# A change to a kernel

A Trainium2 kernel in raw Bass. Each change is traced through the code before it is run; then its result is given, and at the end why.

## The inputs

The reference program's inputs, by name, type and shape:

~~~text
L0_attn_x: float32 [1, 2048, 512]
L0_attn_w_qkv: float32 [512, 1536]
L0_attn_w_out: float32 [512, 512]
L0_attn_q_gain: float32 [16]
L0_ffn_gate_w: float32 [512, 8]
L0_ffn_w_gate: float32 [8, 512, 352]
L0_ffn_w_up: float32 [8, 512, 352]
L0_ffn_w_down: float32 [8, 352, 512]
L0_ffn_sw_gate: float32 [512, 704]
L0_ffn_sw_up: float32 [512, 704]
L0_ffn_sw_down: float32 [704, 512]
~~~

## The kernel

This version passes the check below. Parts that the changes do not touch are left out, as marked.

~~~python
from contextlib import ExitStack
import numpy as np
import concourse.bass as bass
import concourse.mybir as mybir
F32 = mybir.dt.float32
F32R = mybir.dt.float32r
BF16 = mybir.dt.bfloat16
I32 = mybir.dt.int32
U32 = mybir.dt.uint32
ALU = mybir.AluOpType
ACT = mybir.ActivationFunctionType
AX = mybir.AxisListType.X
P = 128
T, D = 2048, 512
NT, KC = T // P, D // P
HEADS, HD = 16, 32
HG = 4
NG = HEADS // HG
CH = 512
NC, TPC = T // CH, CH // P
E, TOPK, FH, FS = 8, 2, 352, 704
MAX_TILES = TOPK * T // P + E - 1
# ... lines 23 to 26 left out
STEP_AT = [0, 4, 12, 24, 40]
# ... lines 28 to 46 left out
         [0, 1, 2, 3, 5, 6, 4, 7, 11, 13, 12, 8, 10, 9, 14, 15]]
DIRECT = {0, 1, 2, 3, 4, 12, 16, 23, 24, 33, 37, 38, 39}
DIRECT_LAST = {0, 1, 2, 3, 5, 12, 13, 22, 24, 31, 32, 33, 38}
ADDING = [i for i in range(NC) if any(n not in DIRECT for n in range(STEP_AT[i], STEP_AT[i + 1]))]
# ... lines 51 to 62 stand in the diff
def first_added(g, i):
    return min(n for n in range(STEP_AT[i], STEP_AT[i + 1]) if n not in direct_of(g))
def work_at(table, slot, g):
    at, at_first = table
    if g == 0:
        for (c, part), n in at_first.items():
            if n == slot:
                yield 0, c, part
    else:
        for (c, part), n in at.items():
            if n == slot:
                yield g, c, part
    if g + 1 < NG:
        for (c, part), n in at.items():
            if n == slot - SLOTS:
                yield g + 1, c, part
PROJECT, NORMALISE, ROTATE = (PROJECT_AT, PROJECT_FIRST), (NORMALISE_AT, NORMALISE_FIRST), (ROTATE_AT, ROTATE_FIRST)
TURN, STACK = (TURN_AT, TURN_FIRST), (STACK_AT, STACK_FIRST)
def step_of(slot):
    i = max(n for n in range(NC) if STEP_AT[n] <= slot)
    return i, ORDER[i][slot - STEP_AT[i]]
def slot_of_key(i, j):
# ... lines 85 to 91 stand in the diff
            return ctx.enter_context(nc.semaphore(name))
        BASE = -(-nc.sbuf_base // 32) * 32
        TOP = 229344
        def at(name, offset, shape, dt):
            size = int(np.prod(shape[1:])) * (2 if dt == BF16 else 4)
            assert BASE + offset + size <= TOP, (name, offset, size)
# ... lines 98 to 111 stand in the diff
        qk = [qk_even, qk_odd]
        squares = at("squares", 180224, [P, 2, TPC, HG, HD], F32)
        squares_third = at("squares_third", 69632, [P, 2, TPC, HG, HD], F32)
        squares_second = at("squares_second", 196608, [P, 2, TPC, HG, HD], F32)
        rope_prod = at("rope_prod", 207360, [P, 2, 2, TPC, HG // 2, HD // 2], F32)
        wqkv_raw = at("wqkv_raw", 129024, [P, KC, 3 * P], F32)
# ... lines 118 to 121 left out
        cos = at("cos", 202752, [P, NC, TPC, HD // 2], F32)
        sin = at("sin", 204800, [P, NC, TPC, HD // 2], F32)
        ident = at("ident", 209408, [P, P], F32)
# ... lines 125 to 129 left out
        shift = at("shift", 210176, [P, HEADS // 2], F32)
        sq_sum = at("sq_sum", 210208, [P, 2, TPC, HG], F32)
        inv_norm = at("inv_norm", 210464, [P, 2, TPC, HG], F32)
        newton = at("newton", 210592, [P, 2, TPC, HG], F32)
        shift_now = at("shift_now", 212128, [P, 2], F32)
        inv_col = at("inv_col", 210720, [P, CH // 32], F32)
        scores = ctx.enter_context(nc.psum_tensor("scores", [P, 2, 2, CH], F32))
        bank = [ctx.enter_context(nc.psum_tensor(f"bank{n}", [P, CH], F32)) for n in range(4)]
        y_ps, sums_ps, qkv_ps, turn_ps = bank
        y_dram = nc.dram_tensor("y_scratch", [NG, P, T], F32, kind="Internal").ap()
        turn_dram = nc.dram_tensor("turn_scratch", [NC, 2, 2, P, CH], F32, kind="Internal").ap()
# ... lines 141 to 148 stand in the diff
        normed = sem("normed")
        q_products, k_products, q_roped, k_roped = sem("q_products"), sem("k_products"), sem("q_roped"), sem("k_roped")
        turned, turn_high, turn_low = sem("turned"), sem("turn_high"), sem("turn_low")
        turn_stored = [sem(f"turn_stored{n}") for n in range(2)]
# ... lines 153 to 159 left out
        x1T_h = at("x1T_h", 0, [P, KC, T], F32R)
        x1T_l = at("x1T_l", 32768, [P, KC, T], F32R)
        x1 = at("x1", 65536, [P, NT, D], F32)
        x_res = at("x_res", 193536, [P, 4, D], F32)
        rows = at("rows", 106496, [P, 4, D], F32)
        y_raw = at("y_raw", 114688, [P, 4, NG, P], F32)
        wo_l = at("wo_l", 122880, [P, NG, D], F32R)
        gw_raw = at("gw_raw", 131072, [P, KC, E], F32)
        gw_split = at("gw_split", 131200, [P, KC, 2 * E], F32R)
        part = at("part", 201728, [2 * E, 2, CH], F32)
        wo_raw = at("wo_raw", 176128, [P, NG, D], F32)
        wo_h = at("wo_h", 185344, [P, NG, D], F32R)
        y_h = at("y_h", 98304, [P, 2, NG, P], F32R)
        y_l = at("y_l", 102400, [P, 2, NG, P], F32R)
        y_first = [at(f"y_first{n}", 8192 * (n // 2) + 4096 + 2048 * (n % 2), [P, NG, P], F32) for n in range(TPC)]
        x_first = [at(f"x_first{n}", 16384 + 8192 * (n // 2) + 4096 + 2048 * (n % 2), [P, D], F32) for n in range(TPC)]
        GATE, UP, DOWN = 0, 2 * KC * FH, 4 * KC * FH
# ... lines 177 to 346 left out
        def load_x_row(sp, t):
            sp.dma_start(x_of(t), x_rows[t * P:(t + 1) * P, :]).then_inc(x_row_loaded[t % 8], 16)
        def load_piece(sp, lot, piece):
# ... lines 350 to 356 left out
            to, n = raw[:, start:], src.shape[1]
            if piece < 2:
                sp.dma_start(to[:, 0:KC * n].rearrange("p (k n) -> p k n", k=KC), src.rearrange("(k p) n -> p k n", p=P)).then_inc(ffn_loaded[piece], 16)
            else:
                sp.dma_start(to[:, 0:2 * D].rearrange("p (k n) -> p k n", k=2), src[0:2 * P].rearrange("(k p) n -> p k n", p=P)).then_inc(ffn_loaded[piece], 16)
                p0 = MIXED if lot == 0 else 0
                sp.dma_start(to[p0:p0 + src.shape[0] - 2 * P, 2 * D:3 * D], src[2 * P:]).then_inc(ffn_loaded[piece], 16)
        def tail_sync(sp):
            for n in range(2):
                sp.wait_ge(y_stored[n], 16 * NC * NG // 2)
            sp.wait_ge(y_ready, NC * NG)
            for t in range(TPC, 2 * TPC):
                load_x_row(sp, t)
            for t in range(2 * TPC, NT):
# ... lines 371 to 373 left out
                if t == 2 * TPC:
                    sp.wait_ge(sums_done, len(ADDING) * NG)
                    sp.wait_ge(wo_low, NG + 1)
# ... lines 377 to 412 left out
        def tail_tensor(pe):
            pe.wait_ge(wo_high, NG + 1)
            pe.wait_ge(wo_low, NG + 1)
            for t in range(NT):
# ... lines 417 to 420 left out
                for m, (ys, ws) in enumerate(((y_h, wo_h), (y_l, wo_h), (y_h, wo_l))):
                    for g in range(NG):
                        mm = nc.tensor.matmul(z_ps[t % 4], ys[:, t % 2, g, :], ws[:, g, :],
                                              start=(m == 0 and g == 0), stop=(m == 2 and g == NG - 1))
                mm.then_inc(projected, 1)
# ... lines 426 to 453 left out
        def pe_tile(pe, j, half, odd):
# ... lines 455 to 473 left out
            if has_last(j):
# ... lines 475 to 477 left out
                for k, (k0, kn) in enumerate(HC):
                    mm = nc.tensor.transpose(ht_ps[0:kn, k * P:(k + 1) * P], hidden[:, k0:k0 + kn], ident[:])
                mm.then_inc(hid_turned, 1)
# ... lines 481 to 487 left out
        def pe_tile_down(pe, j):
# ... lines 489 to 497 left out
            for m, (hs, low) in enumerate(((ht_h, 0), (ht_l, 0), (ht_h, 1))):
                for k, (k0, kn) in enumerate(HC):
                    mm = nc.tensor.matmul(out_tile[:], hs[0:kn, k, :], moving(slot_before, DOWN + (low * 3 + k) * D, D, kn),
                                          start=(m == 0 and k == 0), stop=(m == 2 and k == 2))
            mm.then_inc(tile_done, 1)
        def xt_of(i):
            return (xt_second_h, xt_second_l) if isinstance(i, int) and i == 1 else (xt_h, xt_l)
        def tile_product(to, slot, first, j):
            high, low_part = xt_of(j)
            for m, (xs, low) in enumerate(((high, 0), (low_part, 0), (high, 1))):
                for k in range(KC):
                    mm = nc.tensor.matmul(to[:, 0:FH], xs[:, k, :], moving(slot, first + (low * KC + k) * FH, FH),
                                          start=(m == 0 and k == 0), stop=(m == 2 and k == KC - 1))
            return mm
        def turn_x_tile(pe, i, half, odd):
# ... lines 513 to 521 left out
            for k in range(KC):
                mm = nc.tensor.transpose(xt_ps[:, k * P:(k + 1) * P], (x_second if second else x_tile[odd])[:, k * P:(k + 1) * P], ident[:])
            mm.then_inc(xs_turned, 1)
        def pe_turn_x1(pe, s):
# ... lines 526 to 528 left out
            for k in range(KC):
                mm = nc.tensor.transpose(x1T_ps[s % 2][:, k * P:(k + 1) * P], x1[:, s, k * P:(k + 1) * P], ident[:])
            mm.then_inc(x1_turned, 1)
        def pe_parts(pe, c):
# ... lines 533 to 536 left out
            for m, xs in enumerate((x1T_h, x1T_l)):
                for k in range(KC):
                    mm = nc.tensor.matmul(part_ps[0:2 * E, :], gw_split[:, k, :], xs[:, k, c * CH:(c + 1) * CH],
                                          start=(m == 0 and k == 0), stop=(m == 1 and k == KC - 1))
            mm.then_inc(part_done, 1)
        def pe_logits(pe, c):
            pe.wait_ge(part_copied, c + 1)
            for tt in range(TPC):
                t = TPC * c + tt
                mm = nc.tensor.transpose(logits_ps[:, 2 * E * t:2 * E * (t + 1)], part[:, c % 2, tt * P:(tt + 1) * P], ident[0:2 * E, 0:2 * E])
            mm.then_inc(logits_done, 1)
        def act_copy_parts(act, c):
# ... lines 549 to 551 left out
            nc.scalar.copy(part[:, c % 2], part_ps[0:2 * E, :]).then_inc(part_copied, 1)
        def moving(slot, first, n, rows_=P):
            return ffn_w[0:rows_, bass.ds(slot, 1), first:first + n].rearrange("p a n -> p (a n)")
        def pe_shared(pe, half):
# ... lines 556 to 559 left out
            for c in range(NC + 1):
                for hc, (p0, p1) in enumerate(shared_chunks(half)):
                    b = half * NC + c
                    if c < NC:
# ... lines 564 to 566 left out
                        for which in range(1 if p0 else 2):
                            if half == 1 and c == 0 and hc == 0:
                                pe.wait_ge(ffn_low, PIECES * (lot - 1) + which + 1)
                            for m, (xs, low) in enumerate(((x1T_h, 0), (x1T_l, 0), (x1T_h, 1))):
                                for k in range(KC):
                                    mm = nc.tensor.matmul(scores[:, which, n % 2, :], stationary(half, slot, which, low, k, hc),
                                                          xs[:, k, c * CH:(c + 1) * CH],
                                                          start=(m == 0 and k == 0), stop=(m == 2 and k == KC - 1))
                            mm.then_inc(gated, 2 if p0 else 1)
# ... lines 576 to 586 left out
                    if half == 1 and hc == 0 and c == 1:
                        pe.wait_ge(tile_copied, MAX_TILES)
# ... lines 589 to 605 left out
        def pe_shared_down(pe, half, slot, c, tt, parts):
# ... lines 607 to 612 left out
            for k in parts:
                k0, k1 = shared_chunks(half)[k]
                for m, (hs, low) in enumerate(((hid_h, 0), (hid_l, 0), (hid_h, 1))):
                    mm = nc.tensor.matmul(bank[n % 2][:], hs[k0:k1, k, tt * P:(tt + 1) * P], shared_down(half, slot, low, k),
                                          start=(m == 0 and k == 0), stop=(m == 2 and k == 2))
            if parts[-1] == 2:
                mm.then_inc(down_done, 1)
# ... lines 620 to 629 left out
        def act_split_y(act, t):
            act.wait_ge(y_loaded[t % 4], 16 * (t // 4 + 1))
            if t == 0:
                act.wait_ge(scores_ready, 2 * SLOTS * NG)
            if t >= 2:
                act.wait_ge(projected, t - 1)
            nc.scalar.copy(y_h[:, t % 2], y_of(t)).then_inc(y_high, 1)
        def tail_scalar(act):
            for t in range(NT + 2):
# ... lines 639 to 643 left out
                if t in LOT0_HIGH_AT:
                    piece = LOT0_HIGH_AT.index(t)
                    act.wait_ge(ffn_loaded[piece], 16 if piece < 2 else 32)
                    if piece == 0:
                        act.wait_ge(pv_done, SLOTS * NG)
# ... lines 649 to 665 left out
        def act_split_x(act, i, odd):
# ... lines 667 to 673 left out
            nc.scalar.copy(xt_of(i)[0][:], xt_ps.rearrange("p (k n) -> p k n", k=KC)).then_inc(xt_high, 1)
            if not isinstance(i, int) or i + 2 < MAX_TILES:
                act.dma_start(x_tile[odd][:], xs_dram[bass.ds((i + 2) * P, P), :]).then_inc(xs_loaded[odd], 16)
        def act_tile(act, j, half, odd):
# ... lines 678 to 682 left out
            if has_last(j):
# ... lines 684 to 687 left out
                nc.scalar.copy(ht_h[0:FH - 2 * P, 2], ht_ps[0:FH - 2 * P, 2 * P:3 * P]).then_inc(ht_high, 1)
            if has_next(j):
                act_split_x(act, j + 1, 1 - odd)
            if has_last(j):
# ... lines 692 to 694 left out
                nc.scalar.copy(y_tile[:, 1 - odd], out_tile[:]).then_inc(tile_copied, 1)
# ... lines 696 to 705 left out
        def act_shared(act, half):
            for c in range(NC):
                b = half * NC + c
                for hc, (p0, p1) in enumerate(shared_chunks(half)):
# ... lines 710 to 713 left out
                    if half == 1 and n == 3 * NC:
                        act.wait_ge(ht_low, MAX_TILES)
                        for i in range(2):
                            act.wait_ge(ys_stored[i], 16 * ((MAX_TILES + 1 - i) // 2))
                    nc.scalar.activation(silu[p0:p1, n % 2], scores[0:p1 - p0, 0, n % 2, :], ACT.Silu).then_inc(silu_done, 1)
# ... lines 719 to 723 left out
                    nc.scalar.copy(hid_h[p0:p1, hc], silu[p0:p1, n % 2]).then_inc(hid_high, 1)
# ... lines 725 to 771 left out
        def tail_vector(dve):
# ... lines 773 to 799 left out
            for i in range(TPC // 2, TPC):
                t = NT - TPC + i
                dve.wait_ge(last_powered, 1 if i < TPC - 1 else 2)
                nc.vector.tensor_scalar(x1[:, t], x1[:, t], moments[:, i, 0:1], last_rstd[:, i:i + 1],
                                        ALU.subtract, ALU.mult).then_inc(last_ready, 1)
# ... lines 805 to 815 left out
        def last_deviations(dve, tt):
# ... lines 817 to 823 left out
            part = slice(tiles[0], tiles[-1] + 1)
            nc.vector.tensor_scalar(last_var[:, part], moments[:, part, 1], LN_EPS, None, ALU.add).then_inc(last_steps, 1)
        def pool_last(pool, n):
            part = slice(0, TPC - 1) if n == 0 else slice(TPC - 1, TPC)
# ... lines 828 to 831 left out
        def dve_split_x(dve, i):
            dve.wait_ge(xt_high, i + 1)
            high, low = xt_of(i)
            nc.vector.tensor_tensor(low[:], xt_ps.rearrange("p (k n) -> p k n", k=KC), high[:].bitcast(F32),
                                    ALU.subtract).then_inc(xt_low, 1)
        def dve_tile(dve, j, half, odd):
            if has_last(j):
# ... lines 839 to 841 left out
                nc.vector.tensor_tensor(ht_l[0:FH - 2 * P, 2], ht_ps[0:FH - 2 * P, 2 * P:3 * P],
                                        ht_h[0:FH - 2 * P, 2].bitcast(F32), ALU.subtract).then_inc(ht_low, 1)
# ... lines 844 to 858 left out
        def dve_x1T(dve, s):
            dve.wait_ge(x1T_high, s + 1)
            nc.vector.tensor_tensor(x1T_l[:, :, s * P:(s + 1) * P],
                                    x1T_ps[s % 2].rearrange("p (k n) -> p k n", k=KC),
                                    x1T_h[:, :, s * P:(s + 1) * P].bitcast(F32), ALU.subtract).then_inc(x1T_low, 1)
        def dve_shared(dve, half):
            for c in range(NC):
                b = half * NC + c
                for hc, (p0, p1) in enumerate(shared_chunks(half)):
# ... lines 868 to 870 left out
                    nc.vector.tensor_tensor(silu[p0:p1, n % 2], silu[p0:p1, n % 2], scores[p0:p1, 0 if p0 else 1, n % 2, :], ALU.mult).then_inc(product_done, 1)
# ... lines 872 to 875 left out
                    nc.vector.tensor_tensor(hid_l[p0:p1, hc], silu[p0:p1, n % 2], hid_h[p0:p1, hc].bitcast(F32), ALU.subtract).then_inc(hid_low, 1)
# ... lines 877 to 1033 left out
        def pool_split_wo(pool, piece):
            if piece == 0:
                pool.wait_ge(wo_loaded, 32)
                for which in range(2):
                    pool.wait_ge(turn_stored[which], 32 * NC * NG)
# ... lines 1039 to 1046 left out
            nc.gpsimd.tensor_tensor(low, raw_part, high.bitcast(F32), ALU.subtract).then_inc(wo_low, 1)
        def tail_gpsimd(pool):
            for t in range(NT):
# ... lines 1050 to 1052 left out
                nc.gpsimd.tensor_tensor(y_l[:, t % 2], y_of(t), y_h[:, t % 2].bitcast(F32), ALU.subtract).then_inc(y_low, 1)
# ... lines 1054 to 1062 left out
            pool.wait_ge(zero_filled, 16 * MAX_TILES)
# ... lines 1064 to 1081 left out
            for lot in range(2, LOTS):
                if lot >= 3:
                    pool.wait_ge(tile_done, pool.value_load(start_int[0:1, lot - 2:lot - 1], min_val=1, max_val=MAX_TILES + 1))
                for piece in range(PIECES):
                    split_piece(pool, lot, piece)
            pool.wait_ge(tile_done, MAX_TILES + 1)
            for i in range(2):
                pool.wait_ge(ys_stored[i], 16 * ((MAX_TILES + 1 - i) // 2))
# ... lines 1090 to 1101 left out
        x_rows = x.rearrange("b s d -> (b s) d")
        block = ctx.enter_context(nc.Block())
        def later(g):
            return not isinstance(g, int) or g > 0
        def sums_before(g, i):
            return len(ADDING) * g + ADDING.index(i)
        def has_following(g):
            return not isinstance(g, int) or g + 1 < NG
        def each_group(engine, group):
            for g in range(NG):
                group(g)
        def added(g, slot):
            return (SLOTS - len(DIRECT) - len(ADDING)) * g + sum(n not in direct_of(g) and not is_first(g, n) for n in range(slot + 1))
        def is_first(g, slot):
# ... lines 1116 to 1139 stand in the diff
                if part == 0:
                    sp.wait_ge(zero_made, 1)
                sp.dma_start(rows.rearrange("r d -> (r d)").rearrange("(p m n) -> p m n", p=P, n=P),
                             zeros[:].unsqueeze(1).broadcast_to([P, D // P, P])).then_inc(zero_filled, 16)
            def store_turned(g, c, which):
# ... lines 1145 to 1147 left out
                sp.wait_ge(turn_low, n + 1)
                sp.dma_start(turn_dram[c, which, 1], turned_l[:, which].bitcast(F32)).then_inc(turn_stored[which], 16)
            def stack(g, c, which):
                C = NC * g + c
                stacked, to = ((q_stacked, q_stack[:, c % 2]), (k_stacked, k_stack[:, :, c * CH:(c + 1) * CH]))[which]
# ... lines 1153 to 1161 left out
                for s, part in enumerate(parts):
                    sp.dma_start(to[s * HD:(s + 1) * HD].bitcast(F32),
                                 turn_dram[c, which, part].rearrange("(h d) n -> d h n", d=HD)).then_inc(stacked, 16)
# ... lines 1165 to 1168 left out
            def group(g):
                for slot in range(SLOTS):
# ... lines 1171 to 1179 left out
                    if slot == LOAD_W_AT:
# ... lines 1181 to 1183 left out
                        else:
# ... lines 1185 to 1187 left out
                            sp.dma_start(wo_raw[:], w_out.rearrange("(g p) n -> p g n", p=P)).then_inc(wo_loaded, 16)
                            sp.dma_start(gw_raw[:], gate_w.rearrange("(k p) n -> p k n", p=P)).then_inc(wo_loaded, 16)
# ... lines 1190 to 1193 left out
                if not has_following(g):
                    sp.wait_ge(pv_done, SLOTS * NG)
# ... lines 1196 to 1200 left out
            for kind, n in OPENING:
                if kind == "t":
# ... lines 1203 to 1205 left out
            for g in range(NG):
                group(g)
            tail_sync(sp)
        def pe_project(g, c, tt):
# ... lines 1210 to 1217 stand in the diff
            tok = slice((TPC * c + tt) * P, (TPC * c + tt + 1) * P)
            for m, (xs, ws) in enumerate(((xT_h, wqkv_h), (xT_l, wqkv_h), (xT_h, wqkv_l))):
# ... lines 1220 to 1243 stand in the diff
                nc.tensor.wait_ge(k_roped, 2 * (C + 1))
            if later(g) or c or which:
                nc.tensor.wait_ge(turn_low, 2 * C + which)
            for tt in range(TPC):
                mm = nc.tensor.transpose(turn_ps[:, tt * P:(tt + 1) * P],
                                         qk[c % 2][:, which, tt].rearrange("p h d -> p (h d)"), ident[:])
            mm.then_inc(turned, 1)
        def pe_scores(g, slot):
# ... lines 1252 to 1255 left out
            if slot == first_diagonal(i):
                nc.tensor.wait_ge(k_stacked, 48 * (NC * g + i + 1))
            lo = max(0, (j - TPC * i) * P)
            for p in range(2):
# ... lines 1260 to 1267 stand in the diff
                    mm = nc.tensor.matmul(scores[:, p, hh, lo:CH], k_stack[0:3 * HD, h, j * P:(j + 1) * P],
                                          q_stack[0:3 * HD, i % 2, h, lo:CH], start=True, stop=not by_product)
                    if by_product:
                        mm = nc.tensor.matmul(scores[:, p, hh, lo:lo + P], ident_b[:], mask_b[:],
                                              start=False, stop=True)
                mm.then_inc(scores_ready, 1)
# ... lines 1274 to 1283 left out
        def pool_mask(g, slot):
# ... lines 1285 to 1288 left out
            nc.gpsimd.affine_select(out=block, in_=block, compare_op=ALU.is_ge, fill=0.0, base=0,
                                    pattern=[[0, HG], [1, P]], channel_multiplier=-1).then_inc(masked, 1)
        def pe_values(g, slot):
            i, j = step_of(slot)
            n, step = SLOTS * g + slot, NC * g + i
            if i in ADDING and slot == STEP_AT[i + 1] - 1:
                pe_sums(g, i)
            wait_exponents(nc.tensor, g, slot)
            if slot == STEP_AT[i] and (later(g) or i):
# ... lines 1298 to 1300 left out
            if slot in direct_of(g):
                first = min(direct_of(g) & set(range(STEP_AT[i], STEP_AT[i + 1]))) == slot
                if first and (later(g) or i):
                    nc.tensor.wait_ge(sums_read, step)
                for h in range(HG):
                    nc.tensor.matmul(sums_ps[HD * h:HD * (h + 1), lo:CH], ones[:], exponents(g, slot)[:, h, lo:CH],
                                     start=first, stop=(slot == last))
            for h in range(HG):
                mm = nc.tensor.matmul(y_ps[HD * h:HD * (h + 1), lo:CH],
                                      v_sb[:, j, HD * h:HD * (h + 1)], exponents(g, slot)[:, h, lo:CH],
                                      start=(slot == STEP_AT[i]), stop=(slot == last))
            mm.then_inc(pv_done, 1)
        def pe_sums(g, i):
            nc.tensor.wait_ge(sum_dve, added(g, STEP_AT[i + 1] - 1))
            for h in range(HG):
                mm = nc.tensor.matmul(sums_ps[HD * h:HD * (h + 1), :], ones[:], key_sum[:, h, :],
                                      start=False, stop=(STEP_AT[i + 1] - 1 not in direct_of(g)))
            mm.then_inc(sums_done, 1)
        @block.tensor
# ... lines 1320 to 1328 stand in the diff
            def group(g):
                for slot in range(SLOTS):
                    pe_scores(g, slot)
                    for work in work_at(PROJECT, slot, g):
# ... lines 1333 to 1341 stand in the diff
            pe_values(NG - 1, SLOTS - 1)
            tail_tensor(pe)
# ... lines 1344 to 1351 stand in the diff
            nc.scalar.wait_ge(qkv_done, n + 1)
            if tt == 0 and (later(g) or c >= 2):
                nc.scalar.wait_ge(turned, 2 * (C - 1))
# ... lines 1355 to 1368 stand in the diff
            if later(g) or c:
                nc.scalar.wait_ge(turn_stored[which], 32 * C)
            nc.scalar.copy(turned_h[:, which], turn_ps[:]).then_inc(turn_high, 1)
        def act_copy_y(g, i):
            step = NC * g + i
            nc.scalar.wait_ge(pv_done, SLOTS * g + STEP_AT[i + 1])
            if later(g) or i >= 2:
                nc.scalar.wait_ge(y_stored[i % 2], 16 * (NC // 2 * g + i // 2))
            elif i == 0:
                nc.scalar.wait_ge(norm_steps, 13 + 1)
            nc.scalar.copy(y_norm[:, i % 2, :], y_ps[:]).then_inc(y_copied, 1)
        def act_exp(g, slot):
# ... lines 1381 to 1397 stand in the diff
                nc.scalar.activation(exponents(g, slot)[:, 2 * p:2 * p + 2, lo:CH], scores[:, p, :, lo:CH], ACT.Exp,
# ... lines 1399 to 1405 stand in the diff
                    act_copy_qkv(0, n // TPC, n % TPC)
                else:
                    act_turn_high(0, n // 2, n % 2)
            def group(g):
                if not later(g):
# ... lines 1411 to 1413 left out
                nc.scalar.copy(shift_now[:], shift[:, bass.ds(2 * g, 2)]).then_inc(shift_copied, 1)
                act.wait_ge(shift_copied, g + 1)
                for slot in range(SLOTS):
                    act_exp(g, slot)
                    if slot in STEP_AT and (slot or later(g)):
# ... lines 1419 to 1424 left out
                    if not later(g):
                        for t in LATE_X_AT.get(slot, []):
                            act_x_high(t)
            each_group(act, group)
            act_split_y(act, 0)
            act_copy_y(NG - 1, NC - 1)
# ... lines 1431 to 1441 stand in the diff
                if do == 0:
                    nc.vector.tensor_scalar(out.bitcast(I32), arg.bitcast(I32), 1, None, ALU.arith_shift_right).then_inc(ready, 1)
                else:
# ... lines 1445 to 1457 left out
        def dve_norms(g, c, inside=None):
            C = NC * g + c
            nc.vector.wait_ge(qkv_copied, 4 * (C + 1))
# ... lines 1461 to 1464 left out
            if later(g) or c:
# ... lines 1466 to 1470 left out
        def dve_rotate(g, c):
            C = NC * g + c
            nc.vector.wait_ge(inv_normed, C + 1)
            rows = qk[c % 2][:].rearrange("p w t h d -> p (w t h) d")
            nc.vector.tensor_tensor(rows, rows, inv_norm[:].rearrange("p w t h -> p (w t h)").unsqueeze(2)
                                    .broadcast_to([P, 2 * TPC * HG, HD]), ALU.mult).then_inc(normed, 1)
            rotate(nc.vector, 0, C, c, q_products, q_roped)
        def rotate(engine, which, C, c, products, done):
# ... lines 1479 to 1488 left out
            engine.tensor_tensor(first, first, prod[:, 0], ALU.subtract).then_inc(done, 1)
            engine.tensor_tensor(second, second, prod[:, 1], ALU.add).then_inc(done, 1)
        def dve_turn_low(g, c, which):
            n = 2 * (NC * g + c) + which
            nc.vector.wait_ge(turn_high, n + 1)
            nc.vector.tensor_tensor(turned_l[:, which], turn_ps[:], turned_h[:, which].bitcast(F32),
                                    ALU.subtract).then_inc(turn_low, 1)
# ... lines 1496 to 1522 left out
        def dve_shift(dve):
            dve.wait_ge(tables_loaded, 16 * (3))
# ... lines 1525 to 1529 left out
            nc.vector.tensor_tensor(shift[:], pairs[:, :, 0], pairs[:, :, 1], ALU.max).then_inc(shift_steps, 1)
            dve.wait_ge(shift_steps, 3)
            nc.vector.tensor_scalar(shift[:], shift[:], EXP_SAFE, 0.0, ALU.subtract, ALU.max).then_inc(shift_steps, 1)
            dve.wait_ge(shift_steps, 4)
            nc.vector.tensor_scalar(shift[:], shift[:], -1.0, None, ALU.mult).then_inc(shift_steps, 1)
        @block.vector
        def _(dve):
            for kind, n in OPENING_LOW:
                if kind == "x":
# ... lines 1539 to 1544 stand in the diff
                    dve_norms(0, n)
                elif kind == "rotate":
                    dve_rotate(0, n)
                else:
                    dve_turn_low(0, n // 2, n % 2)
            def group(g):
                for slot in range(SLOTS):
                    for work in work_at(TURN, slot, g):
                        dve_turn_low(*work)
                    if not later(g):
                        for t in LATE_X_AT.get(slot, []):
                            dve_x_low(t)
                    if slot in STEP_AT and (slot or later(g)):
# ... lines 1558 to 1568 left out
            dve_outputs(NG - 1, NC - 1)
            tail_vector(dve)
        def pool_split_w(g):
            nc.gpsimd.wait_ge(w_high, g + 1)
            nc.gpsimd.tensor_tensor(wqkv_l[:], wqkv_raw[:], wqkv_h[:].bitcast(F32), ALU.subtract).then_inc(w_low, 1)
        def pool_rotate(g, c):
            rotate(nc.gpsimd, 1, NC * g + c, c, k_products, k_roped)
        @block.gpsimd
        def _(pool):
            nc.gpsimd.memset(zeros[:], 0.0).then_inc(zero_made, 1)
            nc.gpsimd.memset(ones_b[:], 1.0)
            nc.gpsimd.memset(ident[:], 0.0)
# ... lines 1581 to 1584 left out
            nc.gpsimd.affine_select(out=ident[:], in_=ident[:], compare_op=ALU.not_equal, fill=1.0, base=0,
                                    pattern=[[-1, P]], channel_multiplier=1).then_inc(consts_ready, 1)
            nc.gpsimd.affine_select(out=ident_b[:], in_=ident_b[:], compare_op=ALU.not_equal, fill=1.0, base=0,
                                    pattern=[[-1, P]], channel_multiplier=1)
            nc.gpsimd.affine_select(out=mask_b[:], in_=mask_b[:], compare_op=ALU.is_ge, fill=MASKED, base=0,
# ... lines 1590 to 1596 stand in the diff
            def group(g):
                for slot in range(SLOTS):
                    if is_selected(slot):
                        pool_mask(g, slot)
                    for gg, c, _ in work_at(ROTATE, slot, g):
                        pool_rotate(gg, c)
                    if slot == SPLIT_W_AT and has_following(g):
                        pool_split_w(g + 1)
# ... lines 1605 to 1608 left out
def kernel(L0_attn_x, L0_attn_w_qkv, L0_attn_w_out, L0_attn_q_gain, L0_ffn_gate_w, L0_ffn_w_gate, L0_ffn_w_up,
           L0_ffn_w_down, L0_ffn_sw_gate, L0_ffn_sw_up, L0_ffn_sw_down):
    import concourse.bacc as bacc
    from concourse.bass_utils import run_bass_kernel_spmd
# ... lines 1613 to 1622 stand in the diff
            for name, a in arrays.items()]
    out = nc.dram_tensor("out", L0_attn_x.shape, F32, kind="ExternalOutput").ap()
    build(nc, *args, out)
    result = run_bass_kernel_spmd(nc, [arrays], core_ids=[0])
    return result.results[0]["out"]
~~~

## The check

Each version is built for the chip and then run in the instruction-level simulator with its race detector on. The run must end, and the outputs must be finite and agree with the reference within bounds. A version can fail by a data race, a semaphore race, a deadlock, NaN or inf, wrong values, a read of memory that it has not written, or a refusal by the build. The simulator fills memory that was never written with NaN and refuses most reads of bytes that still belong to an earlier tile. The race detector takes semaphore waits and drains, with what follows from them, as order. Queue order serves between TensorE's matmuls and transposes, except in the row-tile case below; on another engine it does not order a compute instruction's write after an earlier compute instruction's read, whatever the distance. It also counts as data races, when nothing orders them, two engines on one PSUM bank and 32-partition quadrant, reads included; two matmuls from different row tiles of one tiling mode into one bank and quadrant; and two Pool instructions in which different Q7 cores both read or both write the same 16 partitions, the cores being counted from each operand's start partition. A wait on an engine's compute instruction covers its earlier compute instructions. Most reads of SBUF or PSUM bytes last written under another tensor's name are refused, padding included.

## Change 1, to the kernel above

~~~diff
--- before.py
+++ after.py
@@ -51,12 +51,13 @@
 MASK_BY_PRODUCT = {7, 20, 21, 22, 38, 39}
 EARLY = 3 * TPC
 LATE_X_AT = {1: [12], 2: [13], 3: [14], 5: [15]}
-OPENING = [("x", 0), ("x", 1), ("p", 0), ("x", 2), ("p", 1), ("x", 3), ("x", 4), ("p", 2), ("x", 5), ("x", 6),
-           ("p", 3), ("x", 7), ("x", 8), ("p", 4), ("x", 9), ("x", 10), ("p", 5), ("p", 6), ("t", 0), ("p", 7),
-           ("x", 11), ("t", 1), ("p", 8), ("p", 9), ("p", 10), ("p", 11), ("t", 2)]
-OPENING_LOW = [("x", 0), ("w", 0), ("x", 1), ("x", 2), ("x", 3), ("x", 4), ("x", 5), ("x", 6), ("shift", 0), ("norm", 0),
-               ("x", 7), ("rotate", 0), ("t", 0), ("x", 8), ("x", 9), ("norm", 1), ("t", 1), ("x", 10), ("x", 11), ("rotate", 1),
-               ("t", 2)]
+X_UNITS = [[0], [1], [2], [3]] + [[t, t + 1] for t in range(TPC, NT, 2)]
+OPENING = [("p", n) for n in range(9)] + [("t", 0), ("p", 9), ("t", 1), ("p", 10), ("p", 11), ("t", 2)]
+OPENING_HIGH = [("x", 0), ("x", 1), ("x", 2), ("p", 0), ("x", 3), ("p", 1), ("x", 4), ("x", 5), ("p", 2), ("x", 6), ("x", 7),
+                ("p", 3), ("p", 4), ("x", 8), ("p", 5), ("x", 9), ("p", 6), ("x", 10), ("p", 7), ("x", 11),
+                ("t", 0), ("t", 1), ("p", 8), ("p", 9), ("p", 10), ("p", 11), ("t", 2)]
+OPENING_LOW = [("x", 0), ("w", 0), ("x", 1), ("x", 2), ("x", 3), ("x", 4), ("x", 5), ("x", 6), ("x", 7), ("shift", 0), ("norm", 0),
+               ("x", 8), ("rotate", 0), ("x", 9), ("x", 10), ("t", 0), ("x", 11), ("t", 1), ("norm", 1), ("rotate", 1), ("t", 2)]
 FILL_AT = [3, 5, 6, 9, 10, 14, 20, 21, 22, 23, 25, 28, 30]
 def direct_of(g):
     return DIRECT_LAST if isinstance(g, int) and g == NG - 1 else DIRECT
@@ -85,7 +86,7 @@
     return STEP_AT[i] + ORDER[i].index(j)
 def first_diagonal(i):
     return min(slot_of_key(i, j) for j in range(TPC * i, TPC * (i + 1)))
-def build(nc, x, w_qkv, w_out, q_gain, gate_w, w_gate, w_up, w_down, sw_gate, sw_up, sw_down,
+def build(nc, x, x_across, w_qkv, w_out, q_gain, gate_w, w_gate, w_up, w_down, sw_gate, sw_up, sw_down,
           rope_cos, rope_sin, numbers, out):
     with ExitStack() as ctx:
         def sem(name):
@@ -98,14 +99,13 @@
             return nc.alloc_sbuf_tensor_at(name, shape, dt, offset=BASE + offset)
         xT_h = at("xT_h", 0, [P, KC, T], F32R)
         xT_l = at("xT_l", 32768, [P, KC, T], F32R)
+        xT_raw = at("xT_raw", 32768, [P, KC, T], F32)
         k_stack = at("k_stack", 65536, [P, HG, T], F32R)
         q_stack = at("q_stack", 98304, [P, 2, HG, CH], F32R)
         v_sb = at("v_sb", 114688, [P, NT, P], F32)
         wqkv_h = at("wqkv_h", 122880, [P, KC, 3 * P], F32R)
         wqkv_l = at("wqkv_l", 129024, [P, KC, 3 * P], F32R)
         probs = at("probs", 135168, [P, 4, HG, CH], F32)
-        x_early = at("x_early", 135168, [P, EARLY, D], F32)
-        x_late = at("x_late", 167936, [P, NT - EARLY, D], F32)
         key_sum = at("key_sum", 167936, [P, HG, CH], F32)
         qk_even = at("qk_even", 176128, [P, 2, TPC, HG, HD], F32)
         qk_odd = at("qk_odd", 192512, [P, 2, TPC, HG, HD], F32)
@@ -141,8 +141,8 @@
         consts_ready, mask_filled = sem("consts_ready"), sem("mask_filled")
         tables_loaded = sem("tables_loaded")
         shift_steps, shift_copied = sem("shift_steps"), sem("shift_copied")
-        x_loaded = [sem(f"x_loaded{n}") for n in range(NT)]
-        x_turned, xT_high, xT_low = sem("x_turned"), sem("xT_high"), sem("xT_low")
+        x_loaded = [sem(f"x_loaded{n}") for n in range(len(X_UNITS))]
+        xT_high, xT_low = sem("xT_high"), sem("xT_low")
         w_loaded, w_high, w_low = sem("w_loaded"), sem("w_high"), sem("w_low")
         qkv_done, qkv_copied = sem("qkv_done"), sem("qkv_copied")
         norm_steps, inv_normed, sums_inverted = sem("norm_steps"), sem("inv_normed"), sem("sums_inverted")
@@ -1116,24 +1116,24 @@
             return slot not in direct_of(g) and slot == first_added(g, step_of(slot)[0])
         def exponents(g, slot):
             return key_sum[:] if is_first(g, slot) else probs[:, slot % 4]
-        def x_tile_in(t):
-            return x_early[:, t] if t < EARLY else x_late[:, t - EARLY]
-        def xT_bank(t):
-            return scores[:, (t % 4) // 2, t % 2, :] if t < EARLY else turn_ps[:]
+        def qkv_bank(n):
+            return scores[:, 1, n % 3, :] if n < EARLY and n % 3 < 2 else qkv_ps
         def load_w(sp, g):
-            for part in range(3):
-                col = part * D + g * P
-                sp.dma_start(wqkv_raw[:, :, part * P:(part + 1) * P],
-                             w_qkv.rearrange("(k p) n -> p k n", p=P)[:, :, col:col + P]).then_inc(w_loaded, 16)
+            sp.dma_start(wqkv_raw[:], w_qkv[g]).then_inc(w_loaded, 16)
+        def load_x(sp, n):
+            tok = slice(X_UNITS[n][0] * P, (X_UNITS[n][-1] + 1) * P)
+            sp.dma_start(xT_raw[:, :, tok], x_across[:, :, tok]).then_inc(x_loaded[n], 16)
         @block.sync
         def _(sp):
-            sp.dma_start(x_early[:, 0], x_rows[0:P, :]).then_inc(x_loaded[0], 16)
+            load_x(sp, 0)
             load_w(sp, 0)
-            for t in range(1, NT):
-                sp.dma_start(x_tile_in(t), x_rows[t * P:(t + 1) * P, :]).then_inc(x_loaded[t], 16)
+            for n in range(1, 6):
+                load_x(sp, n)
             for to, of in ((cos, rope_cos), (sin, rope_sin)):
-                sp.dma_start(to[:].rearrange("p c t f -> p (c t) f"), of.rearrange("(t p) f -> p t f", p=P)).then_inc(tables_loaded, 16)
+                sp.dma_start(to[:].rearrange("p c t f -> p (c t f)"), of).then_inc(tables_loaded, 16)
             sp.dma_start(gain[:], q_gain.rearrange("(a h) -> a h", a=1).broadcast_to([P, HEADS])).then_inc(tables_loaded, 16)
+            for n in range(6, len(X_UNITS)):
+                load_x(sp, n)
             sp.dma_start(tile_numbers[:], numbers.rearrange("(a h) -> a h", a=1).broadcast_to([P, MAX_TILES])).then_inc(numbers_loaded, 16)
             def fill_zeros(part):
                 rows = xs_dram[part * P:(part + 1) * P, :]
@@ -1210,8 +1210,10 @@
             n = 4 * (NC * g + c) + tt
             if tt == 0 and c == 0:
                 nc.tensor.wait_ge(w_high, g + 1)
-            if later(g) or c or tt:
+            if n >= EARLY:
                 nc.tensor.wait_ge(qkv_copied, n)
+            elif n >= 3:
+                nc.tensor.wait_ge(qkv_copied, n - 2)
             if not later(g):
                 nc.tensor.wait_ge(xT_high, TPC * c + tt + 1)
                 nc.tensor.wait_ge(xT_low, TPC * c + tt + 1)
@@ -1220,24 +1222,11 @@
                 if tt == 0 and c == 0 and m == 2:
                     nc.tensor.wait_ge(w_low, g + 1)
                 for k in range(KC):
-                    mm = nc.tensor.matmul(qkv_ps[:, 0:3 * P], xs[:, k, tok], ws[:, k, :],
+                    mm = nc.tensor.matmul(qkv_bank(n)[:, 0:3 * P], xs[:, k, tok], ws[:, k, :],
                                           start=(m == 0 and k == 0), stop=(m == 2 and k == KC - 1))
             mm.then_inc(qkv_done, 1)
-        def pe_turn_x(t):
-            nc.tensor.wait_ge(x_loaded[t], 16)
-            if t == EARLY:
-                nc.tensor.wait_ge(turn_low, 4)
-            elif t > EARLY:
-                nc.tensor.wait_ge(xT_low, t)
-            elif t >= 4:
-                nc.tensor.wait_ge(xT_low, t - 3)
-            for k in range(KC):
-                mm = nc.tensor.transpose(xT_bank(t)[:, k * P:(k + 1) * P], x_tile_in(t)[:, k * P:(k + 1) * P], ident[:])
-            mm.then_inc(x_turned, 1)
         def pe_turn(g, c, which):
             C = NC * g + c
-            if not later(g) and c == 2:
-                nc.tensor.wait_ge(xT_low, NT)
             if which == 0:
                 nc.tensor.wait_ge(q_roped, 2 * (C + 1))
             else:
@@ -1260,8 +1249,9 @@
                 if later(g) or slot:
                     nc.tensor.wait_ge(exp_done, 2 * n + p - 1)
                 elif p == 0:
-                    nc.tensor.wait_ge(xT_low, EARLY)
                     nc.tensor.wait_ge(triangle_made, 1)
+                else:
+                    nc.tensor.wait_ge(qkv_copied, EARLY - 1)
                 for hh in range(2):
                     h = 2 * p + hh
                     by_product = slot in MASK_BY_PRODUCT
@@ -1320,9 +1310,7 @@
         def _(pe):
             pe.wait_ge(consts_ready, 1)
             for kind, n in OPENING:
-                if kind == "x":
-                    pe_turn_x(n)
-                elif kind == "p":
+                if kind == "p":
                     pe_project(0, n // TPC, n % TPC)
                 else:
                     pe_turn(0, n // 2, n % 2)
@@ -1333,9 +1321,6 @@
                         pe_project(*work)
                     for work in work_at(TURN, slot, g):
                         pe_turn(*work)
-                    if not later(g):
-                        for t in LATE_X_AT.get(slot, []):
-                            pe_turn_x(t)
                     if slot or later(g):
                         pe_values(g if slot else g - 1, (slot - 1) % SLOTS)
             each_group(pe, group)
@@ -1344,8 +1329,8 @@
         def squares_of(g, c):
             return (squares, squares_second, squares_third, squares)[c] if not later(g) else squares
         def act_x_high(t):
-            nc.scalar.wait_ge(x_turned, t + 1)
-            nc.scalar.copy(xT_h[:, :, t * P:(t + 1) * P], xT_bank(t).rearrange("p (k n) -> p k n", k=KC)).then_inc(xT_high, 1)
+            nc.scalar.wait_ge(x_loaded[next(n for n, unit in enumerate(X_UNITS) if t in unit)], 16)
+            nc.scalar.copy(xT_h[:, :, t * P:(t + 1) * P], xT_raw[:, :, t * P:(t + 1) * P]).then_inc(xT_high, 1)
         def act_copy_qkv(g, c, tt):
             C = NC * g + c
             n = 4 * C + tt
@@ -1355,14 +1340,14 @@
             if tt == 0 and c == 0:
                 nc.scalar.wait_ge(w_high, g + 1)
                 nc.scalar.wait_ge(w_low, g + 1)
-            rows = qkv_ps[:, 0:2 * P].rearrange("p (w h d) -> p w h d", w=2, h=HG)
+            rows = qkv_bank(n)[:, 0:2 * P].rearrange("p (w h d) -> p w h d", w=2, h=HG)
             nc.scalar.copy(qk[c % 2][:, :, tt], rows)
             if tt == 0 and (later(g) or c == 3):
                 nc.scalar.wait_ge(norm_steps, 13 * (C - 1) + 1)
             nc.scalar.activation(squares_of(g, c)[:, :, tt], rows, ACT.Square)
             if later(g):
                 nc.scalar.wait_ge(pv_done, SLOTS * (g - 1) + slot_of_key(3, TPC * c + tt) + 1)
-            nc.scalar.copy(v_sb[:, TPC * c + tt, :], qkv_ps[:, 2 * P:3 * P]).then_inc(qkv_copied, 1)
+            nc.scalar.copy(v_sb[:, TPC * c + tt, :], qkv_bank(n)[:, 2 * P:3 * P]).then_inc(qkv_copied, 1)
         def act_turn_high(g, c, which):
             C = NC * g + c
             nc.scalar.wait_ge(turned, 2 * C + which + 1)
@@ -1381,17 +1366,13 @@
             i, j = step_of(slot)
             n = SLOTS * g + slot
             lo = max(0, (j - TPC * i) * P)
-            if not later(g) and slot == 0:
-                nc.scalar.wait_ge(x_turned, EARLY)
             if later(g) or slot >= 4:
                 nc.scalar.wait_ge(pv_done, n - 3)
                 before = added(g if slot >= 4 else g - 1, (slot - 4) % SLOTS)
                 if later(g) or before:
                     nc.scalar.wait_ge(sum_dve, before)
             if is_first(g, slot):
-                if not later(g) and i == ADDING[0]:
-                    nc.scalar.wait_ge(x_turned, NT)
-                else:
+                if later(g) or i != ADDING[0]:
                     nc.scalar.wait_ge(sums_done, sums_before(g, i))
             for p in range(2):
                 nc.scalar.wait_ge(scores_ready, 2 * n + p + 1)
@@ -1399,7 +1380,7 @@
                                      bias=shift_now[:, p:p + 1]).then_inc(exp_done, 1)
         @block.scalar
         def _(act):
-            for kind, n in OPENING:
+            for kind, n in OPENING_HIGH:
                 if kind == "x":
                     act_x_high(n)
                 elif kind == "p":
@@ -1431,11 +1412,14 @@
             tail_scalar(act)
         def dve_x_low(t):
             nc.vector.wait_ge(xT_high, t + 1)
-            nc.vector.tensor_tensor(xT_l[:, :, t * P:(t + 1) * P], xT_bank(t).rearrange("p (k n) -> p k n", k=KC),
+            nc.vector.tensor_tensor(xT_l[:, :, t * P:(t + 1) * P], xT_raw[:, :, t * P:(t + 1) * P],
                                     xT_h[:, :, t * P:(t + 1) * P].bitcast(F32), ALU.subtract).then_inc(xT_low, 1)
         def dve_split_w(g):
-            nc.vector.wait_ge(w_loaded, 48 * (g + 1))
+            nc.vector.wait_ge(w_loaded, 16 * (g + 1))
             nc.vector.tensor_copy(wqkv_h[:], wqkv_raw[:]).then_inc(w_high, 1)
+        def dve_first_w_low():
+            nc.vector.wait_ge(w_high, 1)
+            nc.vector.tensor_tensor(wqkv_l[:], wqkv_raw[:], wqkv_h[:].bitcast(F32), ALU.subtract).then_inc(w_low, 1)
         def dve_rsqrt(out, work, arg, ready, steps, inside=None):
             n = steps
             for do in range(2):
@@ -1539,6 +1523,7 @@
                     dve_x_low(n)
                 elif kind == "w":
                     dve_split_w(0)
+                    dve_first_w_low()
                 elif kind == "shift":
                     dve_shift(dve)
                 elif kind == "norm":
@@ -1590,7 +1575,6 @@
                                     pattern=[[1, P]], channel_multiplier=-1).then_inc(triangle_made, 1)
             nc.gpsimd.affine_select(out=tri_b[:], in_=ones_b[:], compare_op=ALU.is_gt, fill=0.0, base=0,
                                     pattern=[[1, P]], channel_multiplier=-1).then_inc(tables_made, 1)
-            pool_split_w(0)
             pool.wait_ge(tables_loaded, 48)
             for c in range(2):
                 pool_rotate(0, c)
@@ -1613,10 +1597,14 @@
     half = HD // 2
     inv_freq = np.float32(10000.0) ** (-np.arange(half, dtype=np.float32) / np.float32(half))
     theta = np.arange(T, dtype=np.float32)[:, None] * inv_freq.astype(np.float32)[None, :]
-    arrays = dict(x=L0_attn_x, w_qkv=L0_attn_w_qkv, w_out=L0_attn_w_out, q_gain=L0_attn_q_gain,
+    x_across = L0_attn_x.reshape(T, KC, P).transpose(2, 1, 0)
+    w_grouped = L0_attn_w_qkv.reshape(KC, P, 3, NG, P).transpose(3, 1, 0, 2, 4).reshape(NG, P, KC, 3 * P)
+    def by_row(table):
+        return table.reshape(NT, P, half).transpose(1, 0, 2).reshape(P, NT * half)
+    arrays = dict(x=L0_attn_x, x_across=x_across, w_qkv=w_grouped, w_out=L0_attn_w_out, q_gain=L0_attn_q_gain,
                   gate_w=L0_ffn_gate_w, w_gate=L0_ffn_w_gate, w_up=L0_ffn_w_up, w_down=L0_ffn_w_down,
                   sw_gate=L0_ffn_sw_gate, sw_up=L0_ffn_sw_up, sw_down=L0_ffn_sw_down,
-                  rope_cos=np.cos(theta), rope_sin=np.sin(theta), numbers=np.arange(MAX_TILES, dtype=np.float32))
+                  rope_cos=by_row(np.cos(theta)), rope_sin=by_row(np.sin(theta)), numbers=np.arange(MAX_TILES, dtype=np.float32))
     arrays = {name: np.ascontiguousarray(a) for name, a in arrays.items()}
     nc = bacc.Bacc("TRN2", target_bir_lowering=False, num_devices=1)
     args = [nc.dram_tensor(name, a.shape, mybir.dt.from_np(a.dtype), kind="ExternalInput").ap()
~~~

### Trace

1. The hunks, in order.
 - Constants: `X_UNITS`, a shorter `OPENING`, a new `OPENING_HIGH`, a reordered `OPENING_LOW`.
 - `build` gains `x_across`.
 - SBUF: `xT_raw` at 32768; `x_early` and `x_late` go.
 - Semaphores: `x_loaded` sized by units; `x_turned` goes.
 - Helpers and sync: `qkv_bank`, one-DMA `load_w`, `load_x`, tables as flat rows.
 - `pe_project`: new banks and new `qkv_copied` waits. `pe_turn_x` goes, as does a wait in `pe_turn`.
 - `pe_scores`: `xT_low` replaced by `qkv_copied >= 11` at p=1.
 - ACT: `act_x_high` reads `xT_raw`; QKV copies read `qkv_bank(n)`; the `x_turned` waits before exp go.
 - DVE: `dve_x_low` reads `xT_raw`; `w_loaded` 16 per group; `dve_first_w_low`. Pool loses `pool_split_w(0)`.
 - Host: transposed x, grouped w, row-ordered tables.

2. Host layouts. `x.reshape(T, KC, P).transpose(2,1,0)` gives [p,k,t] = x[t, 128k+p], which is the layout of `xT_h`. `w_grouped[g,p,k,part*128+n]` equals w[128k+p, 512*part+128g+n]; the old three DMAs took `col = part * D + g * P`, the same. `by_row` gives [p, t*16+f] = table[128t+p, f], and the destination has 4*4*16 = 256 elements, matching NT*half = 256. All three agree.

3. Units. `X_UNITS` has 4 singles and six pairs, 10 in all. `load_x(0)`, then 1 to 5 (tokens through tile 7), tables, then 6 to 9. The slices are one or two tiles wide and disjoint. t=12 maps to unit 8 and t=15 to unit 9. Each unit's semaphore has a single DMA, so 16 means landed. `tables_loaded` still receives three times 16 = 48.

4. `xT_raw` spans 32768 to 65536 (4*2048*4 = 32768 bytes), exactly the bytes of `xT_l`. Can the DVE write destroy raw data still wanted? For tile t, ACT reads raw after `x_loaded`, increments `xT_high`, and DVE waits `xT_high, t + 1` before its in-place subtract. The in-place operands name identical addresses element by element, and an fp32 tensor_tensor runs only in 1x mode, so no second port runs ahead. The DMA is ordered before the DVE through ACT's wait. Another unit's DMA touches other columns. PE reads columns under `xT_l` only after `xT_low`, hence last written under that name.

5. Weights. `wqkv_raw` and `wqkv_l` both start at 129024. `dve_split_w(0)` waits 16, copies to `wqkv_h`, increments `w_high`; `dve_first_w_low` waits `w_high, 1`, so the same-engine read of `wqkv_h` and the overwrite after the copy's read are both ordered. Could two producers of `w_low` race? Pool's first increment is in `pool_split_w(1)`, behind `w_high >= 2`, which is behind the second weight load. The waits guarding that load are left out. In the printed lines group 0's `w_low` is raised by DVE before that engine can split group 1, and PE's threshold of 1 is met by it.

6. QKV banks. n = 0,1,2,3 use scores[1,0], scores[1,1], qkv_ps, scores[1,0]. n=3 waits `qkv_copied >= 1`, the copy of n=0. n=11 uses qkv_ps and waits 9, so n=8 (also qkv_ps) is copied. n=12 uses qkv_ps and waits 12, covering n=11. n=16 onward waits n. `qkv_copied` sits on the last ACT read of the three, and a wait covers earlier ones. While ACT reads one bank, PE writes one of the other two.

7. Handover to scores. At slot 0, p=0 writes scores[0,*], which nothing has used before. p=1 writes scores[1,*]; last uses are n=9 (bank 0) and n=10 (bank 1). `qkv_copied >= 11` covers n=10. n=11 lies in qkv_ps and needs no cover. Slot 1 and later wait on `exp_done`.

8. Deadlock, first part. PE p0 needs `xT_low` 1, `w_high`, `w_low`: DVE does x0 then w. ACT gives x0, x1, x2 first, then p0, x3, p1 (needs `xT_low` 2), x4, x5. DVE x6 and x7 need ACT's p2, whose PE part needs `xT_low` 3, present. DVE `shift` needs only tables, sent without waits. `norm 0` needs `qkv_copied` 4; ACT p3 needs PE p3 with `xT_low` 4 and copied 1. No cycle.

9. Deadlock, middle. ACT p4 wants PE p4 (`xT_low` 5, copied 2), then x8; DVE x8 follows norm 0. ACT p5, x9, p6, x10, p7, x11 need PE p5 to p7, at most `xT_low` 8 and copied 5. PE p8 needs `xT_low` 9 and copied 6: both arrive. PE t0 needs `q_roped` 2 from DVE rotate 0, which needs no later PE work. ACT t0 follows x11. PE p9 needs `xT_low` 10, DVE x9, placed before DVE's t0. PE t1 needs `turn_low` 1 from DVE t0, fed by ACT t0, and `k_roped` 2 from Pool after tables and rotate 0.

10. Deadlock, end. ACT p8 waits `turned >= 2`, met by PE t1, which precedes p10. PE p10 needs copied 8 (ACT p7) and `xT_low` 11 (DVE x10, done). PE p11 needs copied 9 and `xT_low` 12; DVE x11 follows t0 only. PE t2 needs `q_roped` 4 and `turn_low` 2. DVE t1 waits ACT t1, then norm 1 (copied 8) and rotate 1 follow. ACT t2 also waits `turn_stored[0] >= 32`, raised by SP from its unchanged t order. All queues drain.

11. The qk buffers. c=2 writes `qk_even` only after `turned >= 2`, so moving PE p8 ahead of t0 changes only the PSUM write. c=0 to 2 use separate squares regions.

12. Removed waits. The `x_turned` waits before exp protected `x_early` under `probs` (from 135168) and `x_late` under `key_sum` (167936); both names are gone. `wqkv_raw` ends at 129024+6144 = 135168, just below `probs`. The `xT_low, NT` wait in `pe_turn` and the `turn_low, 4` wait protected turn_ps against x tiles; x no longer enters turn_ps. Pool loses its `w_high` wait, but the constants and `pool_rotate` do not touch weights.

13. Late tiles. ACT at slots 1, 2, 3, 5 copies t=12 to 15, DVE follows, and PE waits `xT_low, t+1` in `pe_project`. PE formerly waited on the same chain earlier, so the new order only loosens it. `PROJECT_FIRST` is left out.

14. Legality. The new operands are SBUF to SBUF on ACT and DVE; the PSUM reads are full 128-partition slices of 384 columns, within one 512-word bank. The DMA sources are three-dimensional with contiguous last runs of 512 bytes or more.

15. Weighing. No failure was found in the printed lines. The riskiest access is the in-place `xT_l` over `xT_raw`, closed by `nc.vector.wait_ge(xT_high, t + 1)`; next is scores[1,*] at slot 0, closed by `wait_ge(qkv_copied, EARLY - 1)`. What remains is unseen users of `w_loaded` or of the old x waits. A pass is forecast.

Verdict before the run: it passes the check (chance of passing: 86 in 100).

### Result

The version passed the check. It also gave the right result on a Trainium2 chip.

## Why change 1 passed

A near version deadlocked:

~~~text
DeadlockException: Deadlock detected!
simulate(): machine quiescent with 42 timeline(s) still parked — deadlock:
  core 0 I-11376: parked on SemWait { wait: SyncWait { sync_type: semaphore, id: 125, ant_name: Some("normed"), wait_mode: sem_ge_imm, wait_value: Some(2), wait_reg: None }, receive_overhead_ns: 35 }
  core 0 I-186: parked on SemWait { wait: SyncWait { sync_type: semaphore, id: 131, ant_name: Some("turn_high"), wait_mode: sem_ge_imm, wait_value: Some(1), wait_reg: None }, receive_overhead_ns: 0 }
[cut]
~~~

From that version to this one:

~~~diff
--- before.py
+++ after.py
@@ -55,6 +55,6 @@
 OPENING = [("p", n) for n in range(9)] + [("t", 0), ("p", 9), ("t", 1), ("p", 10), ("p", 11), ("t", 2)]
 OPENING_HIGH = [("x", 0), ("x", 1), ("x", 2), ("p", 0), ("x", 3), ("p", 1), ("x", 4), ("x", 5), ("p", 2), ("x", 6), ("x", 7),
-                ("p", 3), ("p", 4), ("x", 8), ("p", 5), ("x", 9), ("p", 6), ("x", 10), ("p", 7), ("x", 11), ("p", 8),
-                ("t", 0), ("p", 9), ("t", 1), ("p", 10), ("p", 11), ("t", 2)]
+                ("p", 3), ("p", 4), ("x", 8), ("p", 5), ("x", 9), ("p", 6), ("x", 10), ("p", 7), ("x", 11),
+                ("t", 0), ("t", 1), ("p", 8), ("p", 9), ("p", 10), ("p", 11), ("t", 2)]
 OPENING_LOW = [("x", 0), ("w", 0), ("x", 1), ("x", 2), ("x", 3), ("x", 4), ("x", 5), ("x", 6), ("x", 7), ("shift", 0), ("norm", 0),
                ("x", 8), ("rotate", 0), ("x", 9), ("x", 10), ("t", 0), ("x", 11), ("t", 1), ("norm", 1), ("rotate", 1), ("t", 2)]
@@ -1118,5 +1118,5 @@
             return key_sum[:] if is_first(g, slot) else probs[:, slot % 4]
         def qkv_bank(n):
-            return scores[:, 1, 1, :] if n < EARLY and n % 2 == 0 else qkv_ps
+            return scores[:, 1, n % 3, :] if n < EARLY and n % 3 < 2 else qkv_ps
         def load_w(sp, g):
             sp.dma_start(wqkv_raw[:], w_qkv[g]).then_inc(w_loaded, 16)
@@ -1213,6 +1213,6 @@
             if n >= EARLY:
                 nc.tensor.wait_ge(qkv_copied, n)
-            elif n >= 2:
-                nc.tensor.wait_ge(qkv_copied, n - 1)
+            elif n >= 3:
+                nc.tensor.wait_ge(qkv_copied, n - 2)
             if not later(g):
                 nc.tensor.wait_ge(xT_high, TPC * c + tt + 1)
~~~

The tightest place is the opening order on ACT. `act_copy_qkv` for tile 8 (c=2, tt=0) waits `turned, 2 * (C - 1)`, which is 2, before it writes `qk_even`. PE's second turn raises `turned` to 2. That turn waits `turn_low, 2 * C + which`, which is 1. DVE's `("t", 0)` raises `turn_low` after `turn_high` reaches 1, and ACT's own `("t", 0)` raises `turn_high`.

Each queue issues in program order, so ACT must reach its first turn before tile 8's copy. `("t", 0), ("t", 1), ("p", 8)` in `OPENING_HIGH` ensures that.

The near version had `("p", 8), ("t", 0)`. That gives a cycle: ACT on `turned` 2, PE on `turn_low` 1, DVE on `turn_high` 1, with the `turn_high` increment queued behind ACT's wait. The message shows I-186 parked on `turn_high` >= 1, the value that DVE's first turn waits for; by its low number it is likely SP's first `store_turned`, which waits for the same value. I-11376, on `normed` >= 2, is likely Pool's second rotation, starved because DVE never reaches `("rotate", 1)`. The ACT, PE and DVE waits fall in the cut part, so they are read from the code.

The bank change is not needed to break the cycle: the near version's PE tile 9 needed `qkv_copied` 8, which ACT's tile 7 supplies. The rule comes from the code, and the message agrees with it.

The trace in hindsight. The forecast was right. Steps 9 and 10 decided it: they follow `turned`, `turn_low` and `turn_high` around the loop and find ACT's tile 8 wait met by PE's second turn, with ACT's first turn placed ahead of it. Step 14 is false in "The DMA sources are three-dimensional": `x_across[:, :, tok]` and `w_qkv[g]` are, but the tables from `by_row` have shape [P, NT * half], two dimensions, 128 by 256. Its "slices of 384 columns" is also wrong for the PSUM reads: ACT reads 256 and 128 columns, and 384 is the width of the matmul's output. Neither touches the verdict. Step 5 (waits before the second weight load), step 8 (the body of `dve_shift`) and step 13 (`PROJECT_FIRST`) rested partly on left-out lines. The pass settles the doubts about unseen users of `w_loaded` and of the old x waits for the check.

To carry over. When per-engine work lists are split or reordered, take each item's waits and follow them through the other engines' queues. No item may wait on a count whose producer depends on an item later in its own queue, as tile 8's copy did on the first turn here.
